# A change to a kernel

A Trainium2 kernel in raw Bass. Each change is traced through the code before it is run; then its result is given, and at the end why.

## The inputs

From the reference program:

~~~python
kernel_name = 'mk_metaformer_d4_conv_nhwc768_r4_90e6b5'
~~~

The reference program's inputs, by name, type and shape:

~~~text
x: float32 [1, 16, 16, 192]
L0_conv_wq: float32 [12, 16, 192]
L0_conv_bq: float32 [12, 16]
L0_conv_wk: float32 [12, 16, 192]
L0_conv_bk: float32 [12, 16]
L0_conv_wv: float32 [12, 16, 192]
L0_conv_bv: float32 [12, 16]
L0_conv_rel_pos_h: float32 [31, 16]
L0_conv_rel_pos_w: float32 [31, 16]
L0_conv_proj_w: float32 [192, 192]
L0_conv_proj_b: float32 [192]
L0_ffn_Wg: float32 [192, 8]
L0_ffn_W1: float32 [8, 192, 768]
L0_ffn_b1: float32 [8, 768]
L0_ffn_W2: float32 [8, 768, 192]
L0_ffn_b2: float32 [8, 192]
L1_conv_qkv_w: float32 [192, 576]
L1_conv_qkv_b: float32 [576]
L1_conv_proj_w: float32 [192, 192]
L1_conv_proj_b: float32 [192]
L1_conv_rel_pos_h: float32 [63, 16]
L1_conv_rel_pos_w: float32 [63, 16]
L1_ffn_Wr: float32 [192, 8]
L1_ffn_br: float32 [8]
L1_ffn_Wfc: float32 [8, 192, 768]
L1_ffn_bfc: float32 [8, 768]
L1_ffn_Wproj: float32 [8, 768, 192]
L1_ffn_bproj: float32 [8, 192]
L2_conv_qkv_w: float32 [192, 576]
L2_conv_qkv_b: float32 [576]
L2_conv_proj_w: float32 [192, 192]
L2_conv_proj_b: float32 [192]
L2_conv_rel_pos_h: float32 [63, 16]
L2_conv_rel_pos_w: float32 [63, 16]
L2_ffn_ln1_w: float32 [192]
L2_ffn_ln2_w: float32 [192]
L2_ffn_c_attn_w: float32 [576, 192]
L2_ffn_c_proj_w: float32 [192, 192]
L2_ffn_w_g: float32 [8, 192]
L2_ffn_c_fc: float32 [8, 192, 768]
L2_ffn_c_proj_e: float32 [8, 768, 192]
L3_conv_gate_w: float32 [8, 192]
L3_conv_w1: float32 [8, 768, 192]
L3_conv_b1: float32 [8, 768]
L3_conv_w2: float32 [8, 192, 768]
L3_conv_b2: float32 [8, 192]
L3_conv_ws1: float32 [768, 192]
L3_conv_bs1: float32 [768]
L3_conv_ws2: float32 [192, 768]
L3_conv_bs2: float32 [192]
L3_ffn_Wg_s: float32 [1, 192, 384]
L3_ffn_Wu_s: float32 [1, 192, 384]
L3_ffn_Wd_s: float32 [1, 384, 192]
L3_ffn_Wg_r: float32 [8, 192, 384]
L3_ffn_Wu_r: float32 [8, 192, 384]
L3_ffn_Wd_r: float32 [8, 384, 192]
L3_ffn_W_router: float32 [192, 8]
L3_ffn_expert_bias: float32 [8]
~~~

## The kernel

This version passes the check below. Parts that the changes do not touch are left out, as marked.

~~~python
from contextlib import ExitStack
import concourse.bass as bass
from concourse import mybir
F32 = mybir.dt.float32
F32R = mybir.dt.float32r
U32 = mybir.dt.uint32
ALU = mybir.AluOpType
ACT = mybir.ActivationFunctionType
AX = mybir.AxisListType
P = 128
SIDE = 16
T = SIDE * SIDE
TT = T // P
C = 192
KC = 2
CH = C // KC
CR = C - P
NH = 12
HD = C // NH
SLOT = 64
PAIRS = NH // 2
GROUPS = NH // 4
REL = 2 * SIDE - 1
RELS = 2 * REL
RELW = RELS * NH
RELH = RELW // KC
E = 8
HB = 3
SB = 2
# ... lines 30 to 32 left out
CONST = {}
# ... lines 34 to 36 left out
    CONST[_name] = slice(_at, _at + _n)
    _at += _n
CONST_W = _at
ATTN = (dict(rel=True, eps=1e-6), dict(rel=True, eps=1e-6), dict(rel=True, eps=1e-6), dict(rel=False, eps=1e-5))
# ... lines 41 to 52 left out
BLOCKS = (("attn", 0), ("moe", 0), ("attn", 1), ("moe", 1), ("attn", 2), ("attn", 3), ("moe", 2), ("moe", 3), ("moe", 4))
LN_WEIGHT = {("attn", 3): 0, ("moe", 2): 1}
def metaformer_kernel(nc, a, out):
    ctx = ExitStack()
    with ctx:
        def sb(name, shape, dt=F32):
            return ctx.enter_context(nc.sbuf_tensor(name, shape, dt))
        def sem(name):
# ... lines 61 to 67 stand in the diff
        minus_half = sb("minus_half", [P, TT])
        rstd = sb("rstd", [P, TT])
        xn = sb("xn", [P, TT, C + CR])
        xT = sb("xT", [P, KC, T])
        consts = sb("consts", [P, CONST_W])
        ident = consts[:, CONST["ident"]]
        wqkv = sb("wqkv", [CH, 4, KC, 3 * C])
# ... lines 75 to 108 stand in the diff
        b2 = sb("b2", [9, 3, C])
# ... lines 110 to 116 stand in the diff
        logits = sb("logits", [P, TT, E])
        top8 = sb("top8", [P, TT, 8])
        top_i = sb("top_i", [P, TT, 8], U32)
# ... lines 120 to 122 left out
        first = sb("first", [P, TT, E])
# ... lines 124 to 127 left out
        place = sb("place", [P, TT, E])
        gates = sb("gates", [P, TT, E + 1])
        gT = sb("gT", [E + 1, T])
        disp = probs[:, 0].rearrange("p t h k -> p t (h k)")
# ... lines 132 to 138 stand in the diff
        B_KT, B_QT = (0, 1, 2), (3, 4, 5)
        B_S, B_PT, B_O, B_PROJ = ((6, 7), (0, 1)), (2, 3), (4, 5, 4), (6, 7)
        B_H, B_Y, B_R, B_B2 = (0, 1, 2), (3, 4), 5, 6
        B_LN, B_WARM = (7, 6), 0
        B_XD, B_HP, B_HT, B_YP, B_SUM = (0, 1), ((0, 1), (2, 3)), (5, 6), 7, 4
        x_in, ident_in, c_in, wqkv0_in = sem("x_in"), sem("identity_in"), sem("consts_in"), sem("first_wqkv_in")
# ... lines 145 to 147 left out
        w2_in = [sem(f"expert_w2_in{s}") for s in range(8)]
        rel_out = [sem(f"rel_to_dram{t}") for t in range(TT)]
        rel_in = [sem(f"rel_from_dram{t}") for t in range(TT)]
# ... lines 151 to 157 stand in the diff
        qk_psum, k_ready = sem("qk_psum"), sem("k_ready")
        rel_psum, rel_dve, rel_act = sem("rel_psum"), sem("rel_copied_dve"), sem("rel_copied_act")
        q_ready, q_rel_ready, q_clear = sem("q_ready"), sem("q_rel_ready"), sem("q_rel_cleared")
        kw_psum, kw_act, kw_dve = sem("keys_w_psum"), sem("keys_w_act"), sem("keys_w_dve")
        v_psum, v_ready = sem("v_psum"), sem("v_ready")
        kT_psum, kT_dve, kT_act = sem("kT_psum"), sem("kT_dve"), sem("kT_act")
        qT_psum, qT_dve, qT_act = sem("qT_psum"), sem("qT_dve"), sem("qT_act")
        s_psum, nmax_ready, exp_ready = sem("scores_psum"), sem("nmax_ready"), sem("exp_ready")
# ... lines 166 to 168 left out
        proj_psum = sem("proj_psum")
# ... lines 170 to 191 left out
        def keys_of(n, t):
            return (t + 1) * P if n == 3 else T
        def scores_bank(n, p, t):
            return bank[B_S[p % 2][t]][:, :].rearrange("p (h k) -> p h k", h=2)[:, :, 0:keys_of(n, t)]
# ... lines 196 to 199 left out
        def rel_ap(i, t, along):
            step_h, step_w = SIDE * RELW, RELW
            if along == 0:
                first_at, step_h = t * (SIDE // TT) * NH, step_h + NH
            else:
                first_at, step_w = REL * NH, step_w + NH
            return bass.AP(scratch.tensor, i * T * RELW + t * P * RELW + first_at,
# ... lines 207 to 219 stand in the diff
            def load_expert(m, j, i):
                e = 2 * j + i
                s = e if m == 2 else (i + SHIFT[m]) % 2
                first = isinstance(j, int) and j == 0
                last = 2 * j + BASE[m] + i - 1
                two_slots = s < 2 and not (first and m in (0, 3))
                if s in (4, 5):
# ... lines 227 to 232 stand in the diff
                    sp.wait_ge(w1_lo_ready, 3 * last)
                n2 = a[f"M{m}_w2"].shape[2]
                sp.dma_start(w1[s][0:a[f"M{m}_w1"].shape[1], :], a[f"M{m}_w1"][bass.ds(e, 1)].rearrange("a p n -> (a p) n"))\
                    .then_inc(w1_in[s], 16)
                if two_slots:
                    sp.wait_ge(y_psum, 2 * last)
                sp.dma_start(w2[s][:, 0:n2], a[f"M{m}_w2"][bass.ds(e, 1)].rearrange("a p n -> (a p) n"))\
                    .then_inc(w2_in[s], 16)
            def load_attn(i):
                if i:
                    sp.dma_start(wqkv[:, i], a[f"A{i}_wqkv"]).then_inc(aw_in[i], 16)
                if ATTN[i]["rel"]:
                    sp.dma_start(bq_col[:, i], a[f"A{i}_bq"]).then_inc(aw_in[i], 16)
                    sp.dma_start(reltab[:, i], a[f"A{i}_reltab"]).then_inc(aw_in[i], 16)
                    sp.dma_start(bqkv[:, i], a[f"A{i}_bqkv"].partition_broadcast(P)).then_inc(aw_in[i], 16)
                    sp.dma_start(bproj[:, i], a[f"A{i}_bproj"].partition_broadcast(P)).then_inc(aw_in[i], 16)
                sp.dma_start(wproj[:, i], a[f"A{i}_wproj"]).then_inc(aw_in[i], 16)
            def load_small(m):
                sp.dma_start(wr[0:a[f"M{m}_wr"].shape[0], m], a[f"M{m}_wr"]).then_inc(mw_in[m], 16)
                if MOE[m]["rbias"]:
                    for t in range(TT):
                        sp.dma_start(rbias[:, m // 4, t], a[f"M{m}_rbias"].partition_broadcast(P)).then_inc(mw_in[m], 16)
                if MOE[m]["b"]:
                    n = MOE[m]["n"]
                    k = (0, 1, None, 2)[m]
                    sp.dma_start(b1[:, k, 0:n * 2 * HB], a[f"M{m}_b1"]).then_inc(mw_in[m], 16)
                    sp.dma_start(b2[0:n, k], a[f"M{m}_b2"]).then_inc(mw_in[m], 16)
# ... lines 260 to 267 stand in the diff
                    if ATTN[n]["rel"]:
                        for t in range(TT):
                            sp.wait_ge(rel_dve, TT * n + t + 1)
                            sp.wait_ge(rel_act, TT * n + t + 1)
                            offsets = sides(n) * REL
                            sp.dma_start(scratch[n, t * P:(t + 1) * P, 0:offsets * NH],
                                         relall[:, t, 0:offsets].rearrange("p r n -> p (r n)")).then_inc(rel_out[t], 16)
# ... lines 275 to 281 stand in the diff
                            load_expert(n, 0, i)
                        load_attn(n + 1)
                        load_small(n + 1)
                    elif n == 2:
# ... lines 286 to 288 left out
                        sp.dma_start(lnw[:, :, :], a["lnw"]).then_inc(mw_in[2], 16)
# ... lines 290 to 304 left out
            sp.wait_ge(acc_done, 2 * BASE[-1])
            sp.dma_start(out.rearrange("(t p) c -> p t c", p=P), x[:, :, :]).then_inc(y_out, 16)
            sp.wait_ge(y_out, 16)
        @block.gpsimd
        def _(pool):
            def ln(n):
# ... lines 311 to 337 stand in the diff
                        pool.wait_ge(rinv_ready, TT * g + t + 1)
                        keys = keys_of(n, t)
                        pr = probs[:, p % 2, t, :, 0:keys]
                        pool.tensor_tensor(pr, pr, rinv[:, p % 2, t].unsqueeze(2).broadcast_to([P, 2, keys]), ALU.mult)\
                            .then_inc(p_ready, 1)
            def split(m, j, i):
# ... lines 344 to 347 left out
                for b in range(SB):
# ... lines 349 to 353 left out
                    at = 2 * (HB - SB + b) * C
                    w = w2[s][:, at:at + 2 * C].rearrange("p (c n) -> p c n", c=2)
                    parts = w2_hl[:, 2 * b:2 * (b + 1)]
                    one = consts[:, CONST["ones"]][:, 0:1].unsqueeze(1).broadcast_to([P, 2, C])
                    pool.tensor_tensor(parts[:, :, 0], w, one, ALU.mult).then_inc(w2_hi_ready, 1)
                    pool.wait_ge(w2_hi_ready, SB * g + b + 1)
                    pool.tensor_tensor(parts[:, :, 1], w, parts[:, :, 0].bitcast(F32), ALU.subtract).then_inc(w2_lo_ready, 1)
            nln = 1
            for kind, n in BLOCKS:
                if kind == "attn":
                    if n == 3:
                        ln(nln)
                        nln += 1
                    if n > 0:
                        ln(nln)
                        nln += 1
                    attn(n)
# ... lines 371 to 391 left out
        def _(act):
            def x_transposed(k, weight):
                kind, n = BLOCKS[k]
                split_too = kind == "moe" and not MOE[n]["cap"]
                rows = P if split_too else CH
                for t in range(TT if split_too else 0):
                    act.wait_ge(xT_psum, TT * k + t + 1)
                    act.activation(xT_hi[:, :, t * P:(t + 1) * P], ln_bank(t, P), ACT.Copy).then_inc(xT_hi_ready, 1)
# ... lines 400 to 408 left out
            def attn(n):
                if ATTN[n]["rel"]:
                    for t in range(TT):
                        act.wait_ge(rel_psum, 4 * n + 2 * t + 2)
                        offsets = sides(n) * REL
                        act.activation(relall[:, t, 0:offsets, NH // 2:NH],
# ... lines 415 to 432 stand in the diff
                        for h in range(2):
                            act.activation(probs[:, p % 2, t, h, 0:keys_of(n, t)], scores_bank(n, p, t)[:, h], ACT.Exp,
                                           bias=nmax[:, p % 2, t, h:h + 1],
                                           accum_out=rsum[:, p % 2, t, h:h + 1]).then_inc(exp_ready, 1)
                def outputs(g):
                    act.wait_ge(o_psum, n * PAIRS + 2 * (g + 1))
                    act.activation(oT[:, g, :], bank[B_O[g]][:, 0:T], ACT.Copy).then_inc(o_ready, 1)
                exps(0)
                exps(1)
                for p in range(PAIRS):
                    act.wait_ge(pT_psum, n * PAIRS + p + 1)
                    act.activation(pT[:, p % 2, 0].rearrange("p h t -> p (h t)"), bank[B_PT[0]][:, :], ACT.Copy).then_inc(pT_act, 1)
# ... lines 445 to 449 left out
            def split(m, j, i, b):
# ... lines 451 to 453 left out
                act.activation(w1_cols(w1_hi, b), w1_cols(w1[s], b), ACT.Copy).then_inc(w1_hi_ready, 1)
            def places():
                act.wait_ge(xd_psum, 1)
                act.activation(xdT[:, 0], bank[B_XD[0]][0:CH, :], ACT.Copy, scale=lnw[:, 1, 0:1]).then_inc(xd_act, 1)
# ... lines 458 to 466 left out
                act.activation(combT[:, 2:4, :].rearrange("p a t -> p (a t)"), bank[B_HT[1]][:, :], ACT.Copy).then_inc(combT_act, 1)
                for ep in range(EP):
                    act.wait_ge(hpT_psum, 2 * ep + 1)
                    act.activation(hplaceT[:, 0:384], bank[B_HT[0]][:, 0:384], ACT.Copy).then_inc(hpT_act, 1)
                    if ep + 1 < EP:
                        gelu(ep + 1)
            def moe(m, k):
# ... lines 474 to 480 left out
                def expert(j, i, last=False):
                    g = BASE[m] + i
                    for b in range(HB):
                        act.wait_ge(h_psum, 3 * (2 * j + g) + b + 1)
                        if cfg["act"] == "glu":
                            act.activation(silu_g[:, b, :], bank[B_H[b]][:, 0:T], ACT.Silu).then_inc(silu_ready, 1)
# ... lines 487 to 489 left out
                        else:
                            kb = (0, 1, None, 2)[m]
                            for c in range(2):
                                at = (2 * j + i) * 2 * HB + 2 * b + c
# ... lines 494 to 506 left out
                if cfg["b"]:
                    kb = (0, 1, None, 2)[m]
                    act.wait_ge(gT_psum, kb + 1)
                    act.activation(gT[0:cfg["n"], :], bank[B_R][0:cfg["n"], T:2 * T], ACT.Copy).then_inc(gT_ready, 1)
# ... lines 511 to 513 left out
                if cfg["n"] > E:
                    expert(E // 2, 0, last=True)
# ... lines 516 to 528 stand in the diff
                k += 1
        @block.tensor
        def _(pe):
            def x_transposed(k, n):
                wide = P if BLOCKS[k][0] == "moe" and BLOCKS[k][1] != 2 else CH
# ... lines 534 to 542 left out
            def stay_warm(times, b=B_WARM):
                for _ in range(times):
                    pe.matmul(bank[b][:, 0:T], warm[:, 0:P], warm[:, :], start=True, stop=True)
            def attn(n, k):
                if n == 0:
                    pe.wait_ge(wqkv0_in, 16)
                else:
                    pe.wait_ge(aw_in[n], 96 if ATTN[n]["rel"] else 32)
# ... lines 551 to 558 left out
                def values(*tiles):
                    for t in tiles:
                        for c in range(KC):
# ... lines 562 to 567 stand in the diff
                        pe.wait_ge(aw_in[0], 80)
                    pe.wait_ge(qTs_ready, 2 * (n + 1))
                    for t in range(TT):
                        for h in range(KC):
                            cols = sides(n) * REL * NH // 2
                            pe.matmul(bank[B_REL[2 * t + h]][:, 0:cols], qTs[:, h, t * P:(t + 1) * P], reltab[:, n, 0:cols],
                                      start=True, stop=True).then_inc(rel_psum, 1)
                    values(1)
                for t in range(TT):
                    for c in range(KC):
                        ins = pe.matmul(bank[B_QK[t]][:, 0:2 * C], xT[0:CH, c, t * P:(t + 1) * P], wqkv[:, n, c, 0:2 * C],
                                        start=(c == 0), stop=(c == KC - 1))
                    ins.then_inc(qk_psum, 1)
                if not ATTN[n]["rel"]:
                    values(0, 1)
                if n == 0:
                    pe.wait_ge(rel_dve, TT)
                    pe.wait_ge(rel_act, TT)
                    for i in range(4):
                        half, key_rows = i // 2, range(i % 2 * (SIDE // 2), (i % 2 + 1) * (SIDE // 2))
                        for kh in key_rows:
                            tokens = qTs[:, half, :].rearrange("p (h w) -> p w h", w=SIDE)[:, kh, :]
# ... lines 590 to 641 stand in the diff
                        ins = pe.matmul(bank[B_PROJ[t]][:, 0:C], oT[:, g, t * P:(t + 1) * P], wproj[:, n, g, :],
                                        start=(g == 0), stop=(g == GROUPS - 1))
                        if g == GROUPS - 1:
                            ins.then_inc(proj_psum, 1)
                scores(0)
                scores(1)
                def probs_transposed(p):
                    if p:
                        pe.wait_ge(pT_act, n * PAIRS + p)
                        pe.wait_ge(pT_dve, n * PAIRS + p)
                    for t in range(TT):
                        if p == 0 and t == 0:
                            pe.wait_ge(p_ready_dve, n + 1)
                        else:
                            pe.wait_ge(p_ready, (TT * PAIRS - 1) * n + TT * p + t)
# ... lines 657 to 661 left out
                def values_summed(p):
                    pe.wait_ge(pT_act, n * PAIRS + p + 1)
                    pe.wait_ge(pT_dve, n * PAIRS + p + 1)
                    if p == 4:
                        pe.wait_ge(o_ready, GROUPS * n + 1)
                    for kt in range(TT):
                        for h in range(2):
                            row = 32 * ((2 * p + h) % 4)
                            first_q = kt * P if n == 3 else 0
                            ins = pe.matmul(bank[B_O[p // 2]][row:row + 32, first_q:T], v_st[:, kt, 2 * p + h, :],
# ... lines 672 to 684 stand in the diff
                        scores(p + 2)
                    probs_transposed(p)
                    values_summed(p - 1)
                    if p + 2 >= PAIRS:
# ... lines 689 to 691 left out
            def places():
# ... lines 693 to 721 left out
                def add(ep):
# ... lines 723 to 770 left out
            def moe(m, k):
                cfg = MOE[m]
                pe.wait_ge(mw_in[m], {0: 48, 1: 80, 2: 32, 3: 48, 4: 48}[m])
                def router():
                    pe.wait_ge(xT_act, k + 1)
                    pe.wait_ge(xT_dve, k + 1)
                    for t in range(TT):
                        for c in range(KC):
                            rows = CH if cfg["cap"] else (P, CR)[c]
# ... lines 780 to 782 left out
                def expert(j, i):
# ... lines 784 to 789 left out
                    for b in range(HB):
# ... lines 791 to 793 left out
                        for c2 in range(2):
                            at = (2 * b + c2) * P
# ... lines 796 to 863 left out
        def _(dve):
            own = [0]
            def then(ins):
                own[0] += 1
                ins.then_inc(dve_own, 1)
            def settle():
                dve.wait_ge(dve_own, own[0])
            def ln(n, src, eps, dst=xn, twice=False, m=None, src_at=None):
# ... lines 872 to 879 left out
                dve.tensor_scalar(var_eps[:, :], moments[:, :, 1], eps, None, ALU.add).then_inc(var_ready, 1)
# ... lines 881 to 890 left out
            def x_transposed(k, weight):
                kind, n = BLOCKS[k]
                split_too = kind == "moe" and not MOE[n]["cap"]
                rows = P if split_too else CH
# ... lines 895 to 907 left out
            def attn(n):
                src = tln if n == 3 else x
                scale = float(HD) ** -0.5
# ... lines 911 to 924 stand in the diff
                        vp = bank[B_V][:, t * C:(t + 1) * C].rearrange(heads, h=NH)
                        if ATTN[n]["rel"]:
                            ins = dve.tensor_tensor(v_st[:, t, :, 0:HD], vp, bqkv[:, n, 2 * C:3 * C].rearrange(heads, h=NH), ALU.add)
                        else:
                            ins = dve.tensor_copy(v_st[:, t, :, 0:HD], vp)
                    ins.then_inc(v_ready, 1)
                if ATTN[n]["rel"]:
                    for t in range(TT):
                        dve.wait_ge(rel_psum, 4 * n + 2 * t + 1)
                        offsets = sides(n) * REL
                        dve.tensor_copy(relall[:, t, 0:offsets, 0:NH // 2],
                                        bank[B_REL[2 * t]][:, 0:offsets * NH // 2].rearrange("p (r n) -> p r n", n=NH // 2))\
                            .then_inc(rel_dve, 1)
# ... lines 938 to 977 stand in the diff
                        s = scores_bank(n, p, t)
                        if n == 3:
                            mask = consts[:, CONST["causal"]].unsqueeze(1).broadcast_to([P, 2, P])
# ... lines 981 to 984 left out
                def recip(p, t):
                    dve.wait_ge(exp_ready, 4 * (n * PAIRS + p) + 2 * (t + 1))
# ... lines 987 to 990 left out
                dve.wait_ge(rinv_ready, TT * n * PAIRS + 1)
# ... lines 992 to 997 left out
                for p in range(PAIRS):
# ... lines 999 to 1003 left out
                    dve.wait_ge(pT_psum, n * PAIRS + p + 1)
# ... lines 1005 to 1010 left out
                at = []
                for t in range(TT):
                    dve.wait_ge(proj_psum, TT * n + t + 1)
# ... lines 1014 to 1021 left out
            def moe(m):
# ... lines 1023 to 1035 left out
                dve.tensor_scalar(nmax_l[:, :], top8[:, :, 0], -1.0, None, ALU.mult).then_inc(negm_ready, 1)
# ... lines 1037 to 1078 left out
                def hidden(j, i, last=False):
                    for b in range(HB):
# ... lines 1081 to 1084 left out
                        if cfg["split2"] and b >= HB - SB:
                            part = b - (HB - SB)
                            sb2 = 2 * part
                            dve.wait_ge(h_ready, 3 * (2 * j + BASE[m] + i) + b + 1)
                            dve.tensor_copy(hid_hi[:, sb2:sb2 + 2, :], hid[:, 2 * b:2 * b + 2, :]).then_inc(hid_hi_ready, 1)
                            dve.wait_ge(hid_hi_ready, SB * (2 * j + BASE[m] + i) + part + 1)
                            dve.tensor_tensor(hid_lo[:, sb2:sb2 + 2, :], hid[:, 2 * b:2 * b + 2, :],
                                              hid_hi[:, sb2:sb2 + 2, :].bitcast(F32), ALU.subtract).then_inc(hid_lo_ready, 1)
# ... lines 1093 to 1096 left out
                def add(j, i):
                    g = BASE[m] + i
                    for t in range(TT if cfg["split2"] else 0):
                        dve.wait_ge(y_psum, 2 * (2 * j + g) + t + 1)
                        dve.scalar_tensor_tensor(x[:, t, :], bank[B_Y[t]][:, C:2 * C], gates[:, t, bass.ds(2 * j + i, 1)],
                                                 x[:, t, :], ALU.mult, ALU.add).then_inc(acc_part, 1)
                    for t in range(TT):
# ... lines 1104 to 1106 left out
                        dve.scalar_tensor_tensor(x[:, t, :], bank[B_Y[t]][:, 0:C], gates[:, t, bass.ds(2 * j + i, 1)],
                                                 x[:, t, :], ALU.mult, ALU.add).then_inc(acc_done, 1)
                if cfg["cap"]:
# ... lines 1110 to 1112 left out
                    dve.tensor_scalar(xdT[:, 1], bank[B_XD[1]][0:CH, :], lnw[:, 1, 1:2], None, ALU.mult).then_inc(xd_dve, 1)
# ... lines 1114 to 1146 left out
            nln, at = 0, None
            for k, (kind, n) in enumerate(BLOCKS):
# ... lines 1149 to 1162 left out
                at = (attn if kind == "attn" else moe)(n)
def _layout(i):
    import numpy as np
    def rows(w):
# ... lines 1167 to 1174 left out
        both = np.concatenate([th[:REL], tw if n else tw[::-1]], 0).T
# ... lines 1176 to 1202 left out
    w1 = [i["L0_ffn_W1"], i["L1_ffn_Wfc"], i["L2_ffn_c_fc"],
          np.concatenate([i["L3_conv_w1"], i["L3_conv_ws1"][None]], 0).transpose(0, 2, 1)]
    w2 = [i["L0_ffn_W2"], i["L1_ffn_Wproj"], i["L2_ffn_c_proj_e"],
# ... lines 1206 to 1230 left out
    row = (tok[:, None] // SIDE == np.arange(SIDE)).astype(np.float32)
# ... lines 1232 to 1250 left out
~~~

## The check

Each version is built for the chip and then run in the instruction-level simulator with its race detector on. The run must end, and the outputs must be finite and agree with the reference within bounds. A version can fail by a data race, a semaphore race, a deadlock, NaN or inf, wrong values, a read of memory that it has not written, or a refusal by the build. The simulator fills memory that was never written with NaN and refuses most reads of bytes that still belong to an earlier tile.

## Change 1, to the kernel above

~~~diff
--- before.py
+++ after.py
@@ -61,7 +61,7 @@
             return ctx.enter_context(nc.semaphore(name))
         x = sb("x", [P, TT, C])
         tln = sb("tln", [P, TT, C])
-        xb = sb("xb", [P, TT, C])
+        xb = tln
         stats = sb("stats", [P, TT, 6])
         moments = sb("moments", [P, TT, 2])
         var_eps = sb("var_eps", [P, TT])
@@ -75,34 +75,40 @@
         wproj = sb("wproj", [P, 4, GROUPS, C])
         bqkv = sb("bqkv", [P, 3, 3 * C])
         bproj = sb("bproj", [P, 3, C])
-        bq4 = sb("bq4", [P, 3, C])
+        bq4 = sb("bq4", [P, C])
         bq_col = sb("bq_col", [CH, 3, KC])
         reltab = sb("reltab", [CH, 3, RELH])
-        qTs = sb("qTs", [CH, KC, T])
-        relall = sb("relall", [P, TT, RELS, NH])
-        rel = sb("rel", [P, TT, 2, SIDE, NH])
-        q_st = sb("q_st", [P, TT, NH, SLOT])
-        k_st = sb("k_st", [P, TT, NH, SLOT])
+        att_out = sb("att_out", [P, GROUPS * T + KC * T])
+        oT = att_out[:, 0:GROUPS * T].rearrange("p (g t) -> p g t", g=GROUPS)
+        kf = att_out[:, 0:TT * C].rearrange("p (t c) -> p t c", t=TT)
+        qf = att_out[:, TT * C:2 * TT * C].rearrange("p (t c) -> p t c", t=TT)
+        qTs = att_out[0:CH, GROUPS * T:].rearrange("p (k t) -> p k t", k=KC)
+        att_rel = sb("att_rel", [P, KC * 768 + 768])
+        relall = att_rel[:, 0:TT * RELW].rearrange("p (t r n) -> p t r n", t=TT, r=RELS)
+        rel = att_rel[:, TT * RELW:TT * RELW + TT * 2 * SIDE * NH].rearrange("p (t a r n) -> p t a r n", t=TT, a=2, r=SIDE)
+        q_st = sb("q_st", [P, TT, NH, SLOT], F32R)
+        k_st = sb("k_st", [P, TT, NH, SLOT], F32R)
+        hid = sb("hid", [P, 2 * HB, T])
+        hot_st = hid[:, 0].rearrange("p (t r) -> p t r", t=TT)
+        hotT = sb("hotT", [P, T])
         v_st = sb("v_st", [P, TT, NH, 32])
-        qT = sb("qT", [P, PAIRS, T])
-        kT = sb("kT", [P, PAIRS, 2, T])
-        hplace = sb("hplace", [P, 768])
-        yplace = sb("yplace", [P, C])
+        qT = sb("qT", [P, PAIRS, 2, T], F32R)
+        kT = sb("kT", [P, PAIRS, 2, T], F32R)
+        hplace = att_rel[:, KC * 768:]
+        yplace = bproj[:, 0]
         nmax = sb("nmax", [P, 2, TT, 2])
         rsum = sb("rsum", [P, 2, TT, 2])
         rinv = sb("rinv", [P, 2, TT, 2])
         warm = sb("warm", [P, T])
         probs = sb("probs", [P, 2, TT, 2, T])
         pT = sb("pT", [P, 2, TT, 2, T])
-        oT = sb("oT", [P, GROUPS, T])
         w1 = [sb(f"w1_{s}", [P, KC * 768]) for s in range(4)]
         w2 = [sb(f"w2_{s}", [P, 2 * HB * C]) for s in range(4)]
         w1 += [wqkv[:, :, :, :].rearrange("p i c n -> p (i c n)")[:, k * KC * 768:(k + 1) * KC * 768] for k in range(2)]
         w2 += [wproj[:, :, :, :].rearrange("p i g n -> p (i g n)")[:, 0:2 * HB * C],
                bqkv[:, :, :].rearrange("p i n -> p (i n)")[:, 0:2 * HB * C]]
-        w1 += [kT[:, :, :, :].rearrange("p a h t -> p (a h t)")[:, k * KC * 768:(k + 1) * KC * 768] for k in range(2)]
-        w2 += [qT[:, :, :].rearrange("p a t -> p (a t)")[:, 0:2 * HB * C],
-               relall[:, :, :, :].rearrange("p t r n -> p (t r n)")[:, 0:2 * HB * C]]
+        w1 += [hid[:, :, :].rearrange("p c t -> p (c t)"), att_rel[:, 0:KC * 768]]
+        w2 += [wproj[:, :, :, :].rearrange("p i g n -> p (i g n)")[:, 2 * HB * C:4 * HB * C], att_out[:, 0:2 * HB * C]]
         wr = sb("wr", [P, 5, KC, E])
         rbias = sb("rbias", [P, 2, TT, E])
         b1 = sb("b1", [P, 3, 9 * 2 * HB])
@@ -110,7 +116,6 @@
         lnw = sb("lnw", [CH, 2, KC])
         w1_hi, w1_lo = sb("w1_hi", [P, KC, 768], F32R), sb("w1_lo", [P, KC, 768], F32R)
         xT_hi, xT_lo = sb("xT_hi", [P, KC, T], F32R), sb("xT_lo", [P, T], F32R)
-        hid = sb("hid", [P, 2 * HB, T])
         hid_hi, hid_lo = sb("hid_hi", [P, SC, T], F32R), sb("hid_lo", [P, SC, T], F32R)
         w2_hl = sb("w2_hl", [P, SC, 2, C], F32R)
         silu_g = sb("silu_g", [P, HB, T])
@@ -132,7 +137,7 @@
         comb = probs[:, 1].rearrange("p t h k -> p t (h k)")
         combT = pT[:, 0].rearrange("p t h k -> p (t h) k")
         xdT = pT[0:CH, 1].rearrange("p t h k -> p t (h k)")
-        hplaceT = hid[:, 0:HB, :].rearrange("p c t -> p (c t)")
+        hplaceT = silu_g[:, :, :].rearrange("p c t -> p (c t)")
         scratch = nc.dram_tensor("rel_scratch", [3, T, RELW], F32, kind="Internal").ap()
         bank = [ctx.enter_context(nc.psum_tensor(f"bank{i}", [P, 512], F32)) for i in range(8)]
         B_QT0, B_QK, B_REL, B_V = (0, 2), (1, 2), (3, 4, 5, 6), 7
@@ -151,7 +156,10 @@
         y_out = sem("result_out")
         dve_own, minus_half_ready = sem("dve_own"), sem("minus_half_ready")
         pool_ready, warm_ready = sem("pool_constants_ready"), sem("warm_up_operand_ready")
-        kst_ready = sem("k_onehots_ready")
+        hot_ready, hot_psum, hotT_ready = sem("onehots_staged"), sem("onehotsT_psum"), sem("onehotsT_copied")
+        rowhot_ready, k_hi_ready, q_hi_ready, rel_hi_ready = sem("rowhots_staged"), sem("k_high_ready"), sem("q_high_ready"), sem("rel_high_ready")
+        f_ready = sem("qk_full_ready")
+        qr_psum, qr_dve, qr_act = sem("rel_rows_psum"), sem("rel_rows_dve"), sem("rel_rows_act")
         var_ready, rstd_ready, xn_ready = sem("var_ready"), sem("rstd_ready"), sem("xn_ready")
         xT_psum, xT_act, xT_dve = sem("xT_psum"), sem("xT_act"), sem("xT_dve")
         qTs_psum, qTs_ready = sem("qTs_psum"), sem("qTs_ready")
@@ -207,13 +215,18 @@
                            [[step_h, SIDE // TT], [step_w, SIDE], [1, SIDE * NH]])
         def sides(n):
             return 1 if n == 0 else 2
-        def rel_copies(n, t):
-            return sum(TT * sides(i) for i in range(n)) + (t + 1) * sides(n)
         def kw_bank(i, row):
             return bank[B_REL[i]][row:row + SIDE, 0:3 * P].rearrange("p (a k) -> p a k", a=3)
-        def kw_rows(i, head):
-            row = head * SLOT + HD + SIDE
+        def kw_rows(i, head, row):
             return kT[row:row + SIDE, 3 * (i // 2):3 * (i // 2) + 3, head, (i % 2) * P:(i % 2 + 1) * P]
+        def rel_row(head):
+            return SLOT * (1 - head)
+        def high_low(tile, t):
+            return tile[:, t].rearrange("p n (g s) -> p n g s", s=HD)
+        def rel_slots(t, part, first):
+            return q_st[:, t].rearrange("p (a h) s -> p a h s", h=2)[:, :, ::-1, part * 32 + first * SIDE:part * 32 + 2 * SIDE]
+        def rel_values(t, first):
+            return rel[:, t, first:2].rearrange("p a r n -> p (a r) n").rearrange("p s (a h) -> p a h s", h=2)
         block = ctx.enter_context(nc.Block())
         @block.sync
         def _(sp):
@@ -227,6 +240,7 @@
                     sp.wait_ge(qk_psum, 3 * TT)
                 elif s in (6, 7):
                     sp.wait_ge(s_psum, len(ATTN) * PAIRS * TT)
+                    sp.wait_ge(proj_psum, len(ATTN) * TT)
                 elif m == 3 and first:
                     sp.wait_ge(yp_psum, 1)
                 elif two_slots:
@@ -260,8 +274,8 @@
             sp.dma_start(x[:, :, :], a["x"].rearrange("(t p) c -> p t c", p=P)).then_inc(x_in, 16)
             sp.dma_start(ident, a["consts"][:, CONST["ident"]]).then_inc(ident_in, 16)
             sp.dma_start(wqkv[:, 0], a["A0_wqkv"]).then_inc(wqkv0_in, 16)
+            sp.dma_start(consts[:, P:], a["consts"][:, P:]).then_inc(c_in, 16)
             load_attn(0)
-            sp.dma_start(consts[:, P:], a["consts"][:, P:]).then_inc(c_in, 16)
             load_small(0)
             for kind, n in BLOCKS:
                 if kind == "attn":
@@ -275,7 +289,7 @@
                         for t in range(TT):
                             sp.wait_ge(rel_out[t], 16 * (n + 1))
                             for along in range(sides(n)):
-                                sp.dma_start(rel[:, t, along].rearrange("p r n -> p (r n)"), rel_ap(n, t, along))\
+                                sp.dma_start(rel[:, t, 1 - along].rearrange("p r n -> p (r n)"), rel_ap(n, t, along))\
                                     .then_inc(rel_in[t], 16)
                     if n < 2:
                         for i in range(2):
@@ -311,27 +325,32 @@
                 pool.wait_ge(var_ready, n + 1)
                 pool.tensor_tensor(rstd[:, :], var_eps[:, :], minus_half[:, :], ALU.pow).then_inc(rstd_ready, 1)
             pool.memset(minus_half[:, :], -0.5).then_inc(minus_half_ready, 1)
-            pool.memset(q_st[:, :, :, :], 0.0).then_inc(pool_ready, 1)
+            pool.memset(k_st[:, :, :, 3 * HD:SLOT].bitcast(F32), 0.0).then_inc(pool_ready, 1)
+            pool.memset(q_st[:, :, :, 3 * HD:SLOT].bitcast(F32), 0.0).then_inc(pool_ready, 1)
+            pool.memset(v_st[:, :, :, :], 0.0).then_inc(pool_ready, 1)
+            pool.memset(gates[:, :, E:E + 1], 1.0).then_inc(pool_ready, 1)
             pool.wait_ge(minus_half_ready, 1)
             ln(0)
             pool.wait_ge(xn_ready, TT)
-            pool.memset(k_st[:, :, :, :], 0.0).then_inc(pool_ready, 1)
-            pool.memset(v_st[:, :, :, :], 0.0).then_inc(pool_ready, 1)
-            pool.memset(kT[:, :, :, :], 0.0).then_inc(pool_ready, 1)
-            pool.memset(gates[:, :, E:E + 1], 1.0).then_inc(pool_ready, 1)
             pool.wait_ge(c_in, 16)
-            pool.wait_ge(pool_ready, 2)
+            onehot = consts[:, CONST["onehot"]].rearrange("p (t a r) -> p t a r", t=TT, a=2)
             for t in range(TT):
-                at = CONST["onehot"].start + t * 2 * SIDE
-                oh = consts[:, at:at + 2 * SIDE].unsqueeze(1).broadcast_to([P, NH, 2 * SIDE])
-                pool.tensor_copy(k_st[:, t, :, HD:HD + 2 * SIDE], oh).then_inc(kst_ready, 1)
-                at = CONST["rowhot"].start + t * SIDE
-                oh = consts[:, at:at + SIDE].unsqueeze(1).broadcast_to([P, NH, SIDE])
-                pool.tensor_copy(q_st[:, t, :, HD + SIDE:HD + 2 * SIDE], oh).then_inc(kst_ready, 1)
+                for along in range(2):
+                    oh = onehot[:, t, 1 - along].unsqueeze(1).broadcast_to([P, 4, SIDE])
+                    pool.tensor_copy(hot_st[:, t].rearrange("p (g a r) -> p g a r", g=4, a=2)[:, :, along], oh).then_inc(hot_ready, 1)
             def attn(n):
+                if n == 0:
+                    pool.wait_ge(qT_psum, 3)
+                    for t in range(TT):
+                        at = CONST["rowhot"].start + t * SIDE
+                        for part in range(2):
+                            oh = consts[:, at:at + SIDE].unsqueeze(1).broadcast_to([P, NH, SIDE])
+                            pool.tensor_copy(q_st[:, t, :, part * 32:part * 32 + SIDE], oh).then_inc(rowhot_ready, 1)
                 if not ATTN[n]["rel"]:
-                    pool.wait_ge(qT_psum, 3 * n)
-                    pool.memset(q_st[:, :, :, HD:HD + 2 * SIDE], 0.0).then_inc(q_clear, 1)
+                    pool.wait_ge(s_psum, n * PAIRS * TT)
+                    for head in range(2):
+                        row = rel_row(head)
+                        pool.memset(qT[row:row + SLOT, :, head, :].bitcast(F32), 0.0).then_inc(q_clear, 1)
                 for p in range(PAIRS):
                     g = n * PAIRS + p
                     for t in range(1 if p == 0 else 0, TT):
@@ -415,18 +434,37 @@
                                        bank[B_REL[2 * t + 1]][:, 0:offsets * NH // 2].rearrange("p (r n) -> p r n", n=NH // 2),
                                        ACT.Copy).then_inc(rel_act, 1)
                 if n == 0:
-                    act.wait_ge(pool_ready, 4)
+                    act.wait_ge(pool_ready, 2)
+                for t in range(TT):
+                    act.wait_ge(f_ready, 2 * (TT * n + t) + 1)
+                    act.activation(high_low(k_st, t)[:, :, 0:3:2], kf[:, t].rearrange("p (n d) -> p n d", n=NH).unsqueeze(2)
+                                   .broadcast_to([P, NH, 2, HD]), ACT.Copy).then_inc(k_hi_ready, 1)
+                    act.wait_ge(f_ready, 2 * (TT * n + t) + 2)
+                    act.activation(high_low(q_st, t)[:, :, 0:2], qf[:, t].rearrange("p (n d) -> p n d", n=NH).unsqueeze(2)
+                                   .broadcast_to([P, NH, 2, HD]), ACT.Copy).then_inc(q_hi_ready, 1)
+                if n == 0:
+                    act.wait_ge(hotT_ready, 3)
                     for i in range(4):
                         act.wait_ge(kw_psum, i + 1)
-                        act.activation(kw_rows(i, 0), kw_bank(i, HD + SIDE), ACT.Copy).then_inc(kw_act, 1)
-                rows = HD + SIDE if n == 0 else SLOT
+                        for head in range(2):
+                            row = rel_row(head)
+                            act.activation(kw_rows(i, head, row), kw_bank(i, row), ACT.Copy).then_inc(kw_act, 1)
                 for b in range(3):
                     act.wait_ge(kT_psum, 3 * n + b + 1)
-                    act.activation(kT[0:rows, 2 * b:2 * b + 2, 0, :],
-                                   bank[B_KT[b]][0:rows, :].rearrange("p (a t) -> p a t", a=2), ACT.Copy).then_inc(kT_act, 1)
-                for b in (0, 2):
+                    act.activation(kT[0:SLOT, 2 * b:2 * b + 2, 0, :],
+                                   bank[B_KT[b]][0:SLOT, :].rearrange("p (a t) -> p a t", a=2), ACT.Copy).then_inc(kT_act, 1)
+                for b in range(3):
                     act.wait_ge(qT_psum, 3 * n + b + 1)
-                    act.activation(qT[:, 2 * b:2 * b + 2, :].rearrange("p a t -> p (a t)"), bank[B_QT[b]][:, :], ACT.Copy).then_inc(qT_act, 1)
+                    act.activation(qT[0:SLOT, 2 * b:2 * b + 2, 0, :],
+                                   bank[B_QT[b]][0:SLOT, :].rearrange("p (a t) -> p a t", a=2), ACT.Copy).then_inc(qT_act, 1)
+                if ATTN[n]["rel"]:
+                    for t in range(TT):
+                        act.wait_ge(rel_in[t], 16 * sum(sides(i) for i in range(n + 1)))
+                        act.activation(rel_slots(t, 0, 2 - sides(n)), rel_values(t, 2 - sides(n)), ACT.Copy).then_inc(rel_hi_ready, 1)
+                    for b in range(3):
+                        act.wait_ge(qr_psum, 3 * n + b + 1)
+                        act.activation(qT[0:SLOT, 2 * b:2 * b + 2, 1, :],
+                                       bank[B_KT[b]][0:SLOT, :].rearrange("p (a t) -> p a t", a=2), ACT.Copy).then_inc(qr_act, 1)
                 def exps(p):
                     for t in range(TT):
                         act.wait_ge(nmax_ready, 2 * (n * PAIRS + p) + t + 1)
@@ -516,13 +554,26 @@
                 else:
                     expert(E // 2 - 1, 0)
                     expert(E // 2 - 1, 1, last=True)
+            def onehot_rows(src):
+                for head in range(2):
+                    row = rel_row(head)
+                    act.activation(kT[row:row + SLOT, :, head, :], src[row:row + SLOT, :].unsqueeze(1).broadcast_to([SLOT, PAIRS, T]),
+                                   ACT.Copy).then_inc(hotT_ready, 1)
             k = 0
             for kind, n in BLOCKS:
                 if kind == "moe" and n != 2:
                     for b in range(HB):
                         split(n, 0, 0, b)
+                if (kind, n) == ("attn", 1):
+                    act.wait_ge(s_psum, PAIRS * TT)
+                    act.wait_ge(hotT_ready, 3)
+                    onehot_rows(hotT)
                 x_transposed(k, LN_WEIGHT.get((kind, n)))
                 if kind == "attn":
+                    if n == 0:
+                        act.wait_ge(hot_psum, 1)
+                        onehot_rows(bank[B_QT0[0]][:, T:2 * T])
+                        act.activation(hotT[:, :], bank[B_QT0[0]][:, T:2 * T], ACT.Copy).then_inc(hotT_ready, 1)
                     attn(n)
                 else:
                     moe(n, k)
@@ -562,6 +613,11 @@
                             ins = pe.matmul(bank[B_V][:, t * C:(t + 1) * C], xT[0:CH, c, t * P:(t + 1) * P],
                                             wqkv[:, n, c, 2 * C:3 * C], start=(c == 0), stop=(c == KC - 1))
                         ins.then_inc(v_psum, 1)
+                if n == 0:
+                    pe.wait_ge(hot_ready, 2 * TT)
+                    for t in range(TT):
+                        ins = pe.transpose(bank[B_QT0[0]][:, T + t * P:T + (t + 1) * P], hot_st[:, t, :], ident)
+                    ins.then_inc(hot_psum, 1)
                 if ATTN[n]["rel"]:
                     values(0)
                     if n == 0:
@@ -590,52 +646,70 @@
                             offsets = reltab[:, 0, (REL + SIDE - 1 - kh) * NH // 2:(REL + 2 * SIDE - 1 - kh) * NH // 2]\
                                 .rearrange("p (r a h) -> p h r a", r=SIDE, h=2)
                             for head in range(2):
-                                row = head * SLOT + HD + SIDE
+                                row = rel_row(head)
                                 at = (kh - key_rows[0]) * SIDE
                                 ins = pe.matmul(kw_bank(i, row)[:, :, at:at + SIDE].rearrange("p a k -> p k a"), tokens,
                                                 offsets[:, head], start=True, stop=True)
                         ins.then_inc(kw_psum, 1)
                 if n == 0:
-                    pe.wait_ge(kst_ready, 2 * TT)
+                    pe.wait_ge(pool_ready, 2)
+                    pe.wait_ge(hotT_ready, 3)
                 pe.wait_ge(k_ready, TT * (n + 1))
                 for b in range(3):
-                    if b == 1:
-                        pe.wait_ge(q_ready, TT * (n + 1))
                     for p in range(2):
                         for t in range(TT):
                             h = 2 * (2 * b + p)
                             ins = pe.transpose(bank[B_KT[b]][:, p * T + t * P:p * T + (t + 1) * P],
-                                               k_st[:, t, h:h + 2, :].rearrange("p h s -> p (h s)"), ident)
+                                               k_st[:, t, h:h + 2, :].rearrange("p h s -> p (h s)").bitcast(F32), ident)
                     ins.then_inc(kT_psum, 1)
-                pe.wait_ge(v_ready, n + 1)
-                stay_warm(3 if n < 3 else 0, B_V)
                 if n == 0:
-                    pe.wait_ge(kw_act, 4)
-                    pe.wait_ge(kw_dve, 4)
-                if ATTN[n]["rel"]:
-                    pe.wait_ge(q_rel_ready, rel_copies(n, TT - 1))
-                else:
-                    pe.wait_ge(q_clear, 1)
+                    pe.wait_ge(kw_act, 8)
+                    pe.wait_ge(kw_dve, 8)
+                pe.wait_ge(q_ready, TT * (n + 1))
                 for b in range(3):
                     for p in range(2):
                         for t in range(TT):
                             h = 2 * (2 * b + p)
                             ins = pe.transpose(bank[B_QT[b]][:, p * T + t * P:p * T + (t + 1) * P],
-                                               q_st[:, t, h:h + 2, :].rearrange("p h s -> p (h s)"), ident)
+                                               q_st[:, t, h:h + 2, :].rearrange("p h s -> p (h s)").bitcast(F32), ident)
                     ins.then_inc(qT_psum, 1)
+                pe.wait_ge(v_ready, n + 1)
+                stay_warm(3 if n < 3 else 0, B_V)
+                if ATTN[n]["rel"]:
+                    pe.wait_ge(kT_act, 3 * (n + 1))
+                    pe.wait_ge(kT_dve, 3 * (n + 1))
+                    if n == 0:
+                        pe.wait_ge(rowhot_ready, 2 * TT)
+                    for t in range(TT):
+                        pe.wait_ge(q_rel_ready, TT * n + t + 1)
+                        for b in range(3):
+                            for p in range(2):
+                                h = 2 * (2 * b + p)
+                                ins = pe.transpose(bank[B_KT[b]][:, p * T + t * P:p * T + (t + 1) * P],
+                                                   q_st[:, t, h:h + 2, :].rearrange("p h s -> p (h s)").bitcast(F32), ident)
+                            if t == TT - 1:
+                                ins.then_inc(qr_psum, 1)
+                else:
+                    pe.wait_ge(q_clear, 2)
                 def scores(p):
                     b = p // 2
                     if p == 0:
                         pe.wait_ge(kT_act, 3 * (n + 1))
                         pe.wait_ge(kT_dve, 3 * (n + 1))
-                        pe.wait_ge(qT_act, 2 * n + 1)
-                    if p == 2:
-                        pe.wait_ge(qT_dve, n + 1)
-                    if p == 4:
-                        pe.wait_ge(qT_act, 2 * n + 2)
-                    for t in range(TT):
-                        pe.matmul(scores_bank(n, p, t), qT[:, p, t * P:(t + 1) * P], kT[:, p, :, 0:keys_of(n, t)],
-                                  start=True, stop=True).then_inc(s_psum, 1)
+                        if n < 2:
+                            pe.wait_ge(hotT_ready, 3 + 2 * n)
+                    if p % 2 == 0:
+                        pe.wait_ge(qT_act, 3 * n + b + 1)
+                        pe.wait_ge(qT_dve, 3 * n + b + 1)
+                    if p < 3 and ATTN[n]["rel"]:
+                        ready = (1, 2, 3)[p]
+                        pe.wait_ge(qr_act, 3 * n + ready)
+                        pe.wait_ge(qr_dve, 3 * n + ready)
+                    for t in range(TT):
+                        for h in range(2):
+                            ins = pe.matmul(scores_bank(n, p, t)[:, h], qT[:, p, h, t * P:(t + 1) * P], kT[:, p, h, 0:keys_of(n, t)],
+                                            start=True, stop=True)
+                        ins.then_inc(s_psum, 1)
                 def project(g):
                     pe.wait_ge(o_ready, GROUPS * n + g + 1)
                     for t in range(TT):
@@ -672,13 +746,16 @@
                                             pT[:, p % 2, kt, h, first_q:T], start=(kt == 0), stop=(kt == TT - 1),
                                             skip_group_check=(n == 3))
                     ins.then_inc(o_psum, 1)
-                pe.wait_ge(qT_dve, n + 1)
+                pe.wait_ge(qT_act, 3 * (n + 1))
+                pe.wait_ge(qT_dve, 3 * (n + 1))
+                if ATTN[n]["rel"]:
+                    pe.wait_ge(qr_act, 3 * (n + 1))
+                    pe.wait_ge(qr_dve, 3 * (n + 1))
                 stay_warm(2 if n == 3 else 1, B_PT[0])
                 for p in range(PAIRS):
                     if p == 0:
                         probs_transposed(0)
                         scores(2)
-                        pe.wait_ge(qT_act, 2 * n + 2)
                         continue
                     if p + 2 < PAIRS:
                         pe.wait_ge(p_ready, (TT * PAIRS - 1) * n + TT * p + 1)
@@ -911,14 +988,14 @@
                 heads = "p (h d) -> p h d"
                 if ATTN[n]["rel"]:
                     dve.wait_ge(aw_in[n], 96 if n else 80)
-                    then(dve.tensor_scalar(bq4[:, n, :], bqkv[:, n, 0:C], scale, None, ALU.mult))
+                    then(dve.tensor_scalar(bq4[:, :], bqkv[:, n, 0:C], scale, None, ALU.mult))
                     for h in range(KC):
                         dve.wait_ge(qTs_psum, KC * n + h + 1)
                         dve.tensor_scalar(qTs[:, h, :], bank[B_QT0[h]][0:CH, 0:T], bq_col[:, n, h:h + 1], None, ALU.add)\
                             .then_inc(qTs_ready, 1)
                     settle()
                 if n == 0:
-                    dve.wait_ge(pool_ready, 5)
+                    dve.wait_ge(pool_ready, 4)
                 def values():
                     dve.wait_ge(v_psum, TT * (n + 1))
                     for t in range(TT):
@@ -938,40 +1015,50 @@
                     values()
                 for t in range(TT):
                     dve.wait_ge(qk_psum, TT * n + t + 1)
-                    kp = bank[B_QK[t]][:, C:2 * C].rearrange(heads, h=NH)
+                    kp, qp = bank[B_QK[t]][:, C:2 * C], bank[B_QK[t]][:, 0:C]
                     if ATTN[n]["rel"]:
-                        ins = dve.tensor_tensor(k_st[:, t, :, 0:HD], kp, bqkv[:, n, C:2 * C].rearrange(heads, h=NH), ALU.add)
+                        dve.tensor_tensor(kf[:, t], kp, bqkv[:, n, C:2 * C], ALU.add).then_inc(f_ready, 1)
+                        dve.scalar_tensor_tensor(qf[:, t], qp, scale, bq4[:, :], ALU.mult, ALU.add).then_inc(f_ready, 1)
                     else:
-                        ins = dve.tensor_copy(k_st[:, t, :, 0:HD], kp)
-                    ins.then_inc(k_ready, 1)
-                for t in range(TT):
-                    qp = bank[B_QK[t]][:, 0:C].rearrange(heads, h=NH)
-                    if ATTN[n]["rel"]:
-                        ins = dve.scalar_tensor_tensor(q_st[:, t, :, 0:HD], qp, scale, bq4[:, n, :].rearrange(heads, h=NH),
-                                                       ALU.mult, ALU.add)
-                    else:
-                        ins = dve.tensor_scalar(q_st[:, t, :, 0:HD], qp, scale, None, ALU.mult)
-                    ins.then_inc(q_ready, 1)
+                        dve.tensor_copy(kf[:, t], kp).then_inc(f_ready, 1)
+                        dve.tensor_scalar(qf[:, t], qp, scale, None, ALU.mult).then_inc(f_ready, 1)
+                    dve.wait_ge(f_ready, 2 * (TT * n + t) + 2)
+                    dve.wait_ge(k_hi_ready, TT * n + t + 1)
+                    dve.tensor_tensor(high_low(k_st, t)[:, :, 1], kf[:, t].rearrange(heads, h=NH),
+                                      high_low(k_st, t)[:, :, 0].bitcast(F32), ALU.subtract).then_inc(k_ready, 1)
+                    dve.wait_ge(q_hi_ready, TT * n + t + 1)
+                    dve.tensor_tensor(high_low(q_st, t)[:, :, 2], qf[:, t].rearrange(heads, h=NH),
+                                      high_low(q_st, t)[:, :, 0].bitcast(F32), ALU.subtract).then_inc(q_ready, 1)
                 if not ATTN[n]["rel"]:
                     values()
+                if n == 0:
+                    dve.wait_ge(hotT_ready, 3)
                 for i in range(4 if n == 0 else 0):
-                    dve.wait_ge(kw_psum, i + 1)
-                    dve.tensor_copy(kw_rows(i, 1), kw_bank(i, SLOT + HD + SIDE)).then_inc(kw_dve, 1)
-                rows = HD + SIDE if n == 0 else SLOT
+                    for head in range(2):
+                        row = rel_row(head)
+                        dve.wait_ge(kw_act, 2 * i + head + 1)
+                        dve.tensor_tensor(kw_rows(i, head, row + 32), kw_bank(i, row), kw_rows(i, head, row).bitcast(F32), ALU.subtract)\
+                            .then_inc(kw_dve, 1)
                 for b in range(3):
                     dve.wait_ge(kT_psum, 3 * n + b + 1)
-                    dve.tensor_copy(kT[SLOT:SLOT + rows, 2 * b:2 * b + 2, 1, :],
-                                    bank[B_KT[b]][SLOT:SLOT + rows, :].rearrange("p (a t) -> p a t", a=2)).then_inc(kT_dve, 1)
-                for t in range(TT if ATTN[n]["rel"] else 0):
-                    dve.wait_ge(rel_in[t], 16 * sum(sides(i) for i in range(n + 1)))
-                    for along in range(sides(n)):
-                        dve.tensor_copy(q_st[:, t, :, HD + along * SIDE:HD + (along + 1) * SIDE],
-                                        rel[:, t, along].rearrange("p r n -> p n r")).then_inc(q_rel_ready, 1)
+                    dve.tensor_copy(kT[SLOT:P, 2 * b:2 * b + 2, 1, :],
+                                    bank[B_KT[b]][SLOT:P, :].rearrange("p (a t) -> p a t", a=2)).then_inc(kT_dve, 1)
+                for b in range(3):
+                    dve.wait_ge(qT_psum, 3 * n + b + 1)
+                    dve.tensor_copy(qT[SLOT:P, 2 * b:2 * b + 2, 1, :],
+                                    bank[B_QT[b]][SLOT:P, :].rearrange("p (a t) -> p a t", a=2)).then_inc(qT_dve, 1)
                 if ATTN[n]["rel"]:
                     for t in range(TT):
                         then(dve.tensor_tensor(xb[:, t, :], src[:, t, :], bproj[:, n, :], ALU.add))
-                dve.wait_ge(qT_psum, 3 * n + 2)
-                dve.tensor_copy(qT[:, 2:4, :].rearrange("p a t -> p (a t)"), bank[B_QT[1]][:, :]).then_inc(qT_dve, 1)
+                if ATTN[n]["rel"]:
+                    for t in range(TT):
+                        dve.wait_ge(rel_hi_ready, TT * n + t + 1)
+                        dve.tensor_tensor(rel_slots(t, 1, 2 - sides(n)), rel_values(t, 2 - sides(n)),
+                                          rel_slots(t, 0, 2 - sides(n)).bitcast(F32), ALU.subtract).then_inc(q_rel_ready, 1)
+                    for b in range(3):
+                        dve.wait_ge(qr_psum, 3 * n + b + 1)
+                        dve.tensor_copy(qT[SLOT:P, 2 * b:2 * b + 2, 0, :],
+                                        bank[B_KT[b]][SLOT:P, :].rearrange("p (a t) -> p a t", a=2)).then_inc(qr_dve, 1)
                 def row_max(p, *tiles):
                     for t in tiles or range(TT):
                         dve.wait_ge(s_psum, 2 * (n * PAIRS + p) + t + 1)
~~~

### Trace

**1. Hunks in order.**
- `xb = tln` makes `xb` an alias.
- `bq4` becomes one slice. `oT`, `kf`, `qf` and `qTs` become views of `att_out`, and `relall`, `rel` and `hplace` views of `att_rel`. `q_st`, `k_st`, `qT` and `kT` become F32R, and `qT` gains a head axis. `hid` moves up, and `hot_st` is `hid[:, 0]`. `yplace` is `bproj[:, 0]`. Weight slots 6 and 7 move to `hid`, `att_rel`, `wproj` and `att_out`.
- `hplaceT` moves to `silu_g`. New semaphores and view helpers appear.
- SP: slots 6 and 7 also wait on `proj_psum`, the constants load earlier, and `rel` is indexed `1 - along`.
- Pool: fewer memsets, plus staging of one-hots and row-hots and clearing of `qT`.
- ACT: high parts, one-hot rows and more `qT` copies.
- PE: one-hot transposes into bank 0, a second pass over `q_st`, scores per head.
- DVE: full `kf`/`qf`, low parts, `kw` low rows, `qT` halves.

**2. Sizes.** `relall` takes 2·62·12 = 1488 columns and `rel` 768, so 2256 of `att_rel`'s 2304. `w1[7]` takes 1536 and `hplace` the last 768. `hid` is 6·256 = 1536, exactly one `w1` slot. `wproj` has 4·3·192 = 2304 columns, so `w2[6]` at 1152:2304 fits. `att_out` has 768 + 512 = 1280, and `w2[7]` needs 1152. The net SBUF change is 448 bytes of growth; the total cannot be formed.

**3. Are the recycled weight slots free when SP writes them?** `sp.wait_ge(s_psum, len(ATTN) * PAIRS * TT)` waits for 48, and `sp.wait_ge(proj_psum, len(ATTN) * TT)` for 8. The eighth projection is the last read of `oT` and `wproj`. `qTs`, `relall` and `rel` were last used in attn 2. `hid` was last read in moe 1. The two waits close this.

**4. Do `kf`/`qf` collide with `oT`?** They occupy columns 0:768, as `oT` does. DVE reads them for `k_ready`/`q_ready`; scores need those, and `oT` is written only after `o_psum`. In the next block DVE has passed `proj_psum`. Ordered. `xb` is written only under `ATTN[n]["rel"]`, and attn 3, which uses `tln` as source, is not such a block.

**5. Is the score algebra right?** A key slot is [hi, lo, hi, 0] from `0:3:2` and group 1; a query slot is [hi, hi, lo, x]. The product is hi·hi + hi·lo + lo·hi. In later blocks x holds old relative low values, since `rel_slots(t, 1, ...)` covers 32:64, but the key's last group stays zero from `k_st[:, :, :, 3 * HD:SLOT]`. The old values are finite, so the term is zero.

**6. Do the relative rows meet?** Head 0's extra rows start at `rel_row(0)` = 64, head 1's at 0. `::-1` puts head 0's values in slot 1, transposed to rows 64:128, which DVE copies to `qT[SLOT:P, ..., 0, :]`. Head 1's go to rows 0:64 by ACT. `hot_st` repeats [w, h] four times; the query gives [hi w, hi h, lo w, lo h]. For n = 0, w holds the row-hot and the keys hold `kw` hi at row and lo at row + 32. Consistent. Whether the builder accepts `::-1`, or a memset through `.bitcast(F32)` before an F32R matmul, the Trainium skill does not say.

**7. Semaphore counts.** `hotT_ready` reaches 2 + 1 = 3, then 5 in attn 1; scores wait for `3 + 2 * n`, so 3 and 5. `kw_act` reaches 4·2 = 8, as does `kw_dve`, and DVE's first wait is 1, its last 8. `rowhot_ready` reaches 4. `q_rel_ready` gains two per relative block: 2, 4, 6. `pool_ready` ends at 4, matching DVE's wait. `qr_psum` gains 3 per block.

**8. Can the order deadlock?** In attn 0 ACT waits `f_ready`, which needs `qk_psum`, issued by PE before the `kw` matmuls; ACT then serves `kw`. Pool waits `qT_psum` 3, which PE reaches after `q_ready` and `kw_*` 8. PE then waits `rowhot_ready`. No cycle.

**9. Later PSUM reuse.** The second `q_st` pass rewrites banks 0, 1 and 2 after `kT_act` and `kT_dve` at 3(n+1). `scores(1)` writes banks 0 and 1, and `ready = (1, 2, 3)[p]` makes it wait for 2. Bank 2 is warmed only after all `qr_*`. ACT and DVE halves of a bank split at partition 64, separate quadrants. The `kw` pair also differs: after `kw_act` 1, DVE reads rows 64:80 while ACT reads rows 0:16.

**10. Does bank 0 get the same care in attn 0?** `B_QT0` is (0, 2). DVE reads the first half by `dve.tensor_scalar(qTs[:, h, :], bank[B_QT0[h]][0:CH, 0:T], ...)`: bank 0, partitions 0 to 95, columns 0:256. It starts after `aw_in[0]` 80 and `qTs_psum` 1. PE's new lines are `pe.wait_ge(hot_ready, 2 * TT)` and then `pe.transpose(bank[B_QT0[0]][:, T + t * P:...])`: bank 0, all partitions, columns 256:512.

**11. What orders those two?** `hot_ready` comes from Pool after `xn_ready` and `c_in`; neither follows the DVE read. The printed wait on `qTs_ready` stands later, after `values(0)`. So PE may write bank 0 while DVE reads it. Lines 551 to 558 are left out, and a wait there cannot be ruled out; no printed line supplies one.

**12. The ACT side.** `act.wait_ge(hot_psum, 1)` precedes `onehot_rows(bank[B_QT0[0]][:, T:2 * T])`, which reads rows 64:128 and then 0:64 of bank 0. DVE's read of rows 0:96 may still be running or be held by `aw_in[0]`. ACT waits on nothing from DVE here. The columns are disjoint, but the Trainium skill's PSUM page says two engines on one bank and quadrant collide whatever the columns, two reads included.

**13. Weighing.** Aliases, counts, algebra and later bank turns hold on the printed lines. What remains is bank 0 in attn 0: the PE transpose and the ACT reads against DVE's `qTs` read, with no ordering shown. It comes early, before any score. Because the columns are disjoint, a detector that goes by bytes alone would let it through, and hidden lines could order it. The forecast is a data race through a PSUM bank conflict, held with moderate confidence.

Verdict before the run: it fails with a data race (chance of passing: 46 in 100).

### Result

The version failed with a data race.

~~~text
PsumBankConflict: PSUM bank conflict (core 0): DVE READ(bank0) and the earlier PE WRITE(bank0) both use PSUM bank 0, partitions 0-31, and nothing orders them: the earlier instruction is PE instruction #16 and engine DVE is only synchronized with PE instructions through #12.
Prior Instruction I-1853 :  PE Matmult out=[dt.float32@bank0_set+384:[[512, 128], [1, 128]]] in=[dt.float32@consts_set:[[680, 128], [1, 128]], dt.float32@hid_set+128:[[1536, 128], [1, 128]]] start_tensor_calc=True stop_tensor_calc=True is_transpose=True tile_size=(128, 128) tile_position=(0, 0)  update:S[onehotsT_psum]++1
Current Instruction I-4581 : DVE TensorScalarPtr wait:S[qTs_psum]>=1 out=[dt.float32@att_out_set+768:[[1280, 96], [1, 256]]] in=[dt.float32@bank0_set:[[512, 96], [1, 256]], dt.float32@bq_col_set:[[6, 96], [1, 1]]] op0=AluOpType.add reverse0=False op1=AluOpType.bypass reverse1=False apply_transpose=False is_tensor_scalar_addr=False is_scalar_tensor_tensor=False is_tensor_tensor_scan=False negate_second_output=False  update:S[qTs_ready]++1
~~~

## Trying a fix

Steps 10 and 11 found it: PE instruction #16, I-1853, transposes into bank 0, and DVE's I-4581, synchronized only through #12, reads that bank for `qTs`. The transposes need `qTs_ready` 1 first; this also orders step 12's ACT reads, which follow `hot_psum`.

~~~diff
--- before.py
+++ after.py
@@ -616,4 +616,5 @@
                 if n == 0:
                     pe.wait_ge(hot_ready, 2 * TT)
+                    pe.wait_ge(qTs_ready, 1)
                     for t in range(TT):
                         ins = pe.transpose(bank[B_QT0[0]][:, T + t * P:T + (t + 1) * P], hot_st[:, t, :], ident)
~~~

DVE's first `qTs_ready` increment completes the bank 0 read. PE then transposes, and ACT reads after `hot_psum`, so all three turns are ordered. DVE needs only the loads and earlier PE work, so no cycle is added. PE's later wait for 2 still protects bank 2, and no space or count changes. The remaining risk is a later fault that this early stop hid, in the aliases, left-out lines or numeric bounds; passing is likelier. Chance of passing: 83 in 100.

The patched version failed with a data race.

~~~text
RaceCondition: Serialization hazard (Pool instruction with Q7 core 4 writing SBUF partitions 64-79 then Pool instruction with Q7 core 0 writing SBUF partitions 64-79): the earlier instruction is Pool instruction #122 and engine Pool is only synchronized with Pool instructions through #121 when the current instruction issues; two Q7 cores both reading, or both writing, the same 16 SBUF partitions at the same time can corrupt data and hang the Pool engine (seen on trn2 hardware). Make the Pool engine wait for the earlier instruction's completion before it issues the current one.
Earlier instruction:
I-600 :  PL TensorTensor wait:S[var_ready]>=7 out=[dt.float32@rstd_set:[[2, 128], [1, 2]]] in=[dt.float32@var_eps_set:[[2, 128], [1, 2]], dt.float32@minus_half_set:[[2, 128], [1, 2]]] op=AluOpType.pow  update:S[rstd_ready]++1
Current instruction:
[cut]
~~~

### A second try, on top of the first

The first fault is gone, and one that it hid now shows. In attn 3 Pool runs `ln` twice. The second is I-600, Pool #122, waiting for `var_ready` 7: its core 4 writes partitions 64-79 of `rstd`. The current instruction is cut. The next printed Pool write is the change's `qT` memset: `rel_row(0)` is 64, and cores are counted from that start, so core 0 writes partitions 64-79. `pool.wait_ge(s_psum, n * PAIRS * TT)` covers attn 0 to 2 only, so #122 may still run. Pool must wait for its own `rstd_ready`, which has seven increments, `nln`, by then. The second memset starts at 0, where cores match those of `ln` and partitions are disjoint from the first. The later `probs` multiplies follow `q_clear` 2 through scores and `rinv_ready`.

~~~diff
--- before.py
+++ after.py
@@ -349,4 +349,5 @@
                 if not ATTN[n]["rel"]:
                     pool.wait_ge(s_psum, n * PAIRS * TT)
+                    pool.wait_ge(rstd_ready, nln)
                     for head in range(2):
                         row = rel_row(head)
~~~

`nln` is 7 when `attn(3)` runs, and calls `ln(0)` to `ln(6)` raise `rstd_ready` seven times. The last increment is #122's own completion, so the memset starts only after it, with no cycle and no new space. The run already got past the bank 0 conflict and three attention blocks. What may remain is a fault in attn 3 or the later expert blocks, with reused slots, or in the final values. Chance of passing: 84 in 100.

The patched version passed the check.

The pass confirms that these two waits end both reported races and introduce no deadlock; not run on a chip. Both waits cure. In attn 0, `qTs_ready` 1 is the least order that covers the bank 0 read, and the one-hot transposes and `values(0)` give up their overlap with it. In attn 3 Pool gives up overlap of `ln` with the memset. Seven `ln` calls rest partly on left-out lines, but `var_ready` 7 in the message supports them. The second message's current instruction is cut: that it is the `qT` memset from partition 64 is read from the printed code, and the pass with a wait just before that memset bears it out. No further printed place needs mending.

## Why change 1 failed

The deciding rule is in the Trainium skill's PSUM page and the first message: two engines must be ordered on one bank and quadrant, even at disjoint columns. Before the change no printed PE write entered bank 0 between the `qTs` matmuls and PE's wait on `qTs_ready`, so that wait was enough.

The second fault has its own rule, given in its message: two Q7 cores must not both write, or both read, the same 16 partitions at once, and Pool's program order does not prevent it. In a Pool compute instruction the cores are counted from the operand's start partition. Before the change the memset after `ln` cleared a slice of `q_st` over all 128 partitions, so each core kept its own sixteen. The change moved it to `qT[row:row + SLOT]`, whose first start is 64.

A run on a chip can go wrong if the bank 0 accesses overlap: the page measured `PSUM_COLLISION` and wrong read data for this pairing.

The trace in hindsight. The forecast was right about the first fault. Steps 10 and 11 decided it, and they hold.

Step 11 left open a wait in the omitted lines; the message settles that none orders the pair. Step 13's doubt about a detector that goes by bytes is settled too: this one goes by bank and partitions. Step 6's doubts about `::-1` and `.bitcast(F32)` on a memset are settled for the build, since the version ran.

The second conflict, ACT against DVE in step 12, is not in the messages; the patched version orders it, because `hot_psum` there follows `qTs_ready` 1. Step 3's claim that `hid` "was last read in moe 1" rests on left-out lines.

The trace missed the Pool hazard in attn 3. Steps 7 and 8 checked counts and cycles, but no step asked which Q7 core serves which partitions in the `qT` memset that starts at 64. So step 13 was wrong that only bank 0 in attn 0 remained.

To carry over. When a change adds an engine's access to a PSUM bank, even in unused columns, list every other engine's access to that bank's quadrants and find the wait that orders each; here the wait on `qTs_ready` existed but stood after the new transposes.
